# A change to a kernel

A Trainium2 kernel in Tile. Each change is traced through the code before it is run; then its result is given, and at the end why.

## The inputs

The reference program's inputs, by name, type and shape:

~~~text
x: float32 [1250, 512]
src: int32 [21250]
dst: int32 [21250]
edge_attr_64: float32 [21250, 64]
L0_gnn_Wq: float32 [512, 2048]
L0_gnn_bq: float32 [2048]
L0_gnn_Wk: float32 [512, 2048]
L0_gnn_bk: float32 [2048]
L0_gnn_Wv: float32 [512, 2048]
L0_gnn_bv: float32 [2048]
L0_gnn_Wskip: float32 [512, 2048]
L0_gnn_bskip: float32 [2048]
L0_gnn_Wlin: float32 [2048, 512]
L0_gnn_blin: float32 [512]
L0_gnn_gamma: float32 [512]
L0_gnn_beta: float32 [512]
L0_ffn_gate_w: float32 [4, 512]
L0_ffn_thr_w: float32 [1, 512]
L0_ffn_fc1_w: float32 [4, 512, 512]
L0_ffn_lora_A: float32 [4, 512, 16]
L0_ffn_lora_B: float32 [4, 16, 512]
L0_ffn_fc2_w: float32 [4, 512, 512]
L1_gnn_u: float32 [1, 16]
L1_gnn_W1: float32 [576, 1024]
L1_gnn_b1: float32 [1024]
L1_gnn_W2: float32 [1024, 512]
L1_gnn_b2: float32 [512]
L1_ffn_Wq: float32 [512, 512]
L1_ffn_bq: float32 [512]
L1_ffn_Wk: float32 [512, 512]
L1_ffn_bk: float32 [512]
L1_ffn_Wv: float32 [512, 512]
L1_ffn_bv: float32 [512]
L1_ffn_Wo: float32 [512, 512]
L1_ffn_bo: float32 [512]
L1_ffn_g1: float32 [512]
L1_ffn_beta1: float32 [512]
L1_ffn_g2: float32 [512]
L1_ffn_beta2: float32 [512]
L1_ffn_Wg: float32 [512, 8]
L1_ffn_bg: float32 [8]
L1_ffn_W1: float32 [8, 512, 256]
L1_ffn_b1: float32 [8, 256]
L1_ffn_W2: float32 [8, 256, 512]
L1_ffn_b2: float32 [8, 512]
~~~

## The kernel

This version passes the check below. Parts that the changes do not touch are left out, as marked.

~~~python
import math
from contextlib import ExitStack
import concourse.bass as bass
import concourse.tile as tile
from concourse import mybir
from concourse._compat import with_exitstack
from concourse.bass import ds
from concourse.masks import make_identity
F32 = mybir.dt.float32
F16 = mybir.dt.float16
I32 = mybir.dt.int32
AF = mybir.ActivationFunctionType
OP = mybir.AluOpType
AX = mybir.AxisListType
PSUM = bass.MemoryType.PSUM
DRAM = bass.MemoryType.DRAM
P = 128
N = 1250
D = 512
NB = 10
NP = NB * P
# ... lines 22 to 25 left out
WR = 16
NW = NP // WR
WC = 3
# ... lines 29 to 31 left out
NG = NW // 2
# ... lines 33 to 35 left out
BIG = 1e30
EPS = 1e-5
SA = 4.0
SW = 32.0
SP = 4096.0
# ... lines 41 to 46 left out
def body(ctx: ExitStack, tc: tile.TileContext, A, out, dbg=None):
# ... lines 48 to 51 left out
    dram = ctx.enter_context(tc.tile_pool(name="dram", bufs=1, space=DRAM))
    psum_es = ctx.enter_context(ExitStack())
    psum = psum_es.enter_context(tc.tile_pool(name="psum", bufs=2, space=PSUM))
    small = ctx.enter_context(tc.tile_pool(name="small", bufs=4))
    def bank(tag, name):
        return psum.tile([P, 512], F32, name=name, tag=tag, bufs=2)
    def split(hi, lo, src, scale):
        first = nc.scalar.activation(hi, src, AF.Copy, scale=float(scale))
        nc.vector.scalar_tensor_tensor(lo, src, float(scale), hi, op0=OP.mult, op1=OP.subtract)
        return first
# ... lines 62 to 68 left out
    def split_bias(hi, lo, src, bias):
        nc.scalar.activation(hi, src, AF.Identity, bias=bias)
        nc.vector.scalar_tensor_tensor(lo, src, bias, hi, op0=OP.add, op1=OP.subtract)
    def split_relu(hi, lo, src):
        nc.scalar.activation(hi, src, AF.Relu)
        nc.vector.scalar_tensor_tensor(lo, src, 0.0, hi, op0=OP.max, op1=OP.subtract)
    def mm3(ps, lh, ll, rh, rl, start, stop):
        nc.tensor.matmul(ps, lh, rh, start=start, stop=False)
        nc.tensor.matmul(ps, lh, rl, start=False, stop=False)
        nc.tensor.matmul(ps, ll, rh, start=False, stop=stop)
    minus_half = consts.tile([P, 1], F32)
    nc.vector.memset(minus_half, -0.5)
    def ln_stats(src, eps, tag, n=P):
        st = small.tile([P, 6], F32, name="st", tag=tag + "st")
        nc.vector.bn_stats(st[:n], src)
        mv = small.tile([P, 2], F32, name="mv", tag=tag + "mv")
        nc.vector.bn_aggr(mv[:n], st[:n])
        ve = small.tile([P, 1], F32, name="ve", tag=tag + "ve")
        nc.vector.tensor_scalar(ve[:n], mv[:n, 1:2], float(eps), None, op0=OP.add)
        rs = small.tile([P, 1], F32, name="rs", tag=tag + "rs")
        nc.gpsimd.tensor_tensor(rs[:n], ve[:n], minus_half[:n], op=OP.pow)
        return mv[:n, 0:1], rs[:n]
    def layernorm(dst, src, eps, tag, n=P):
        mu, rs = ln_stats(src, eps, tag, n)
        nc.vector.tensor_scalar(dst, src, mu, rs, op0=OP.subtract, op1=OP.mult)
    def norm_affine(dst, src, gamma, add, eps, tag, n=P, tmp=None):
        mu, rs = ln_stats(src, eps, tag, n)
        tmp = dst if tmp is None else tmp
        nc.vector.scalar_tensor_tensor(tmp, src, mu, gamma, op0=OP.subtract, op1=OP.mult)
        nc.vector.scalar_tensor_tensor(dst, tmp, rs, add, op0=OP.mult, op1=OP.add)
# ... lines 99 to 234 left out
    def fold(x, s, es):
# ... lines 236 to 239 left out
        tmp = wes.enter_context(tc.tile_pool(name="ftmp", bufs=1, side="right"))
        fes = wes.enter_context(ExitStack())
        one = fes.enter_context(tc.tile_pool(name="f1", bufs=1))
        two = fes.enter_context(tc.tile_pool(name="f2", bufs=2))
        man = wes.enter_context(ExitStack())
        man.enter_context(tc.manual_schedule())
        loaded, pieces = [], []
        live = Ctx()
        live.n = 0
# ... lines 249 to 258 left out
        def piece():
            assert not full()
            w, r, k, n, eye = loaded.pop(0)
            if w.t is None:
                w.t = spl.tile([P, 2, 4, D], F16, name="wspl", tag="spl")
                live.n += 1
            if eye:
                for q in range(n):
                    c = k + q
                    nc.vector.tensor_tensor(r[:, q, c * P:(c + 1) * P], r[:, q, c * P:(c + 1) * P], ident, op=OP.add)
            split(w.t[:, 0, k:k + n], w.t[:, 1, k:k + n], r[:, :n], SW)
            w.done = k + n
            ahead()
# ... lines 272 to 284 left out
        def columns():
# ... lines 286 to 291 left out
            bb = one.tile([P, 4, 4], F32, name="bb")
# ... lines 293 to 325 left out
        def norm_rows(b):
# ... lines 327 to 331 left out
            if b > 0:
                yr = two.tile([P, 2, D], F16, name="yr", bufs=3)
# ... lines 334 to 345 left out
        def vecs(w1, w2, h):
# ... lines 347 to 354 left out
            split(x.u[:, 0, :, h], x.u[:, 1, :, h], pb[:, 4:8], 1.0 / SA)
        UT = {}
        def alone(b):
            xt = s.xts[1 + b % 2]
            pr = bank("S", "pr")
# ... lines 360 to 362 left out
            nc.vector.scalar_tensor_tensor(ut, pr[:, :4], 1.0 / (SA * SW * math.sqrt(D)), x.cst, op0=OP.mult, op1=OP.add)
# ... lines 364 to 369 left out
        def rows(wl, h, brow):
            pb = bank("S", "pbr")
# ... lines 372 to 383 left out
        for k in range(4):
            for w, n in zip(qk[0], ("wqT", "wkT")):
                pieces.append((w, A[n], 0, k, 1, False))
# ... lines 387 to 396 left out
        next(ew)
# ... lines 398 to 401 left out
        def st():
            norm_stats(next(stats))
        def nr():
            norm_rows(next(norms))
        def ed():
            next(ew)
        def wi():
            next(wins)
# ... lines 410 to 413 left out
        for c, beside in enumerate(((st,), (ed, st), (columns,), (piece,))):
# ... lines 415 to 419 left out
        run(piece)
        for i in range(4):
            split(G[0][:, 0, i], G[0][:, 1, i], pgs[i], 1.0 / SW)
        vecs(*qk[0], 0)
        retire(*qk[0])
        beside = {1: ((piece, st), (piece, st), (piece, st), (piece, st), (st, st, st, norm_scales)),
                  2: ((wi, piece), (norm_shifts, piece, nr), (piece, nr, wi), (piece, nr), (nr, nr, ed)),
                  3: ((piece, nr), (piece, nr), (piece, nr), (piece, nr), (nr, nr, lora))}
        run(piece, piece, ed, wi, st)
# ... lines 429 to 453 left out
        split(cf[:, 0], cf[:, 1], pc[:64], 1.0 / SW)
# ... lines 455 to 460 left out
        nc.vector.tensor_scalar(brow, brow, SA * SW, None, op0=OP.mult)
        blocks = iter(range(NB))
        def more():
            if len(loaded) and not full():
                piece()
            b = next(blocks, None)
# ... lines 467 to 473 left out
        for q in range(4):
            s.tnext(q)
            piece()
        psk = [bank(t, "psk") for t in ("t", "t", "z", "z")]
        for h in range(4):
# ... lines 479 to 481 left out
            if h == 1:
                for g in range(2):
                    s.turn(g)
# ... lines 485 to 498 left out
        for i in range(4):
            split(x.sk[:, 0, i], x.sk[:, 1, i], psk[i], 1.0 / SW)
        split(x.brs[:, 0], x.brs[:, 1], brow, 1.0)
        wes.close()
    def counts(tmp, b, gsrc):
        cn = tmp.tile([P, 1], F32, name="cn")
        nc.vector.tensor_scalar(cn, gsrc[:, 2 * EA:], 1.0, None, op0=OP.max)
        nc.vector.reciprocal(cn, cn)
# ... lines 507 to 510 left out
        bb = slice(b * P, (b + 1) * P)
        nc.vector.tensor_tensor(gsrc[:, :EA], gsrc[:, :EA], gsrc[:, EA:2 * EA], op=OP.add)
        gh = tmp.tile([P, P], F16, name="gh")
        nc.scalar.activation(gh[:, :EA], gsrc[:, :EA], AF.Copy, scale=cn)
        nc.vector.scalar_tensor_tensor(gh[:, EA:], gsrc[:, :EA], cn, gh[:, :EA], op0=OP.mult, op1=OP.subtract)
        nc.sync.dma_start(ghd[bb, :], gh)
# ... lines 517 to 533 left out
    EPA = EPS * (SA * SW) ** 2
    def sparse(es, x):
# ... lines 536 to 539 left out
        U = one.tile([P, NG], F32, name="U")
# ... lines 541 to 545 left out
        TT = [one.tile([P, 2, 4, 8, WR, 4], F16, name="TT0")]
        xts = s.xts = [one.tile([P, 8, P], F16, name=f"xts{i}") for i in range(3)]
        XG = []
# ... lines 549 to 565 left out
        def load_u():
            uv = ud.rearrange("(g w d) h -> w (d h) g", w=2, d=WR)
            for w in range(2):
                nc.sync.dma_start(U[w * 64:w * 64 + 64], uv[w])
        def load_dst(b, slot=None):
# ... lines 571 to 579 left out
        def turn(g):
            nc.sync.dma_start_transpose(XT[g % 2].rearrange("p w c k e -> p (w c k) e"), XG[g % 4][:WP].rearrange("p w c n -> p (w c n)"))
        def tnext(q):
# ... lines 583 to 592 left out
            for m in range(4):
                h, j = divmod(4 * k + m, 4)
                src = ps[:, m * P:(m + 1) * P].rearrange("p (w d) -> p w d", d=WR)
                split_bias(t[:, 0, j, :, :, h], t[:, 1, j, :, :, h], src, TB[:, h, j:j + 1])
        def soft(g):
            t = TT[g // 4 % 2]
            ps = bank("S", "pS")
# ... lines 600 to 606 left out
            nc.vector.tensor_scalar(pe, DB[g % 2], rid[:, g:g + 1], -BIG, op0=OP.not_equal, op1=OP.mult)
            mx = small.tile([P, 1], F32, name="mx")
            nc.vector.tensor_tensor_reduce(pe, ps[:, :WE], pe, op0=OP.add, op1=OP.max, scale=1.0, scalar=-BIG, accum_out=mx)
            nm = small.tile([P, 1], F32, name="nm")
            nc.vector.tensor_scalar(nm, mx, -SC, 1e20, op0=OP.mult, op1=OP.min)
            eb = small.tile([P, 1], F32, name="eb")
            uu = U[:, g:g + 1]
            nc.vector.tensor_scalar(eb, nm, uu, uu, op0=OP.subtract, op1=OP.add)
            den = small.tile([P, 1], F32, name="den")
            nc.scalar.activation(pe, pe, AF.Exp, bias=eb, scale=SC, accum_out=den)
            rc = small.tile([P, 1], F32, name="rc")
            nc.vector.tensor_scalar(den, den, 1e-30, 1.0 / SP, op0=OP.max, op1=OP.mult)
            nc.vector.reciprocal(rc, den)
            p2 = ph
            pv = pe.rearrange("p (c e) -> p c e", c=WC)
            nc.scalar.activation(p2[:, 0, :, :WP], pv, AF.Copy, scale=rc)
            nc.vector.scalar_tensor_tensor(p2[:, 1, :, :WP], pv, rc, p2[:, 0, :, :WP], op0=OP.mult, op1=OP.subtract)
        def turn_p(g):
            nc.sync.dma_start_transpose(PTT[g % 2].rearrange("p a c n -> p (a c) n"), ph.rearrange("p a c n -> p (a c n)"))
        def loop():
            with ExitStack() as es:
                one = es.enter_context(tc.tile_pool(name="l1", bufs=1))
                two = es.enter_context(tc.tile_pool(name="l2", bufs=2))
                es.enter_context(tc.manual_schedule())
                XG.append(one.tile([P, 2, WC, 2 * D], F16, name="xg3"))
                TT.append(one.tile([P, 2, 4, 8, WR, 4], F16, name="TT1"))
# ... lines 633 to 635 left out
                def zgroup(g):
                    pt = PTT[g % 2]
                    ps = bank("z", "pz")
                    for c in range(WC):
                        for a, k in ((0, 0), (0, 1), (1, 0)):
                            for w in range(2):
                                ww = slice(w * 64, w * 64 + 64)
# ... lines 643 to 645 left out
                    split(ZR[g][:, 0], ZR[g][:, 1], ps, 1.0 / SP)
                def turn_z(g):
                    nc.sync.dma_start_transpose(ZT[g // 4 % 2][:, :, g % 4], ZR.pop(g).rearrange("p a n -> p (a n)"))
# ... lines 649 to 653 left out
                def outpart(b, h):
# ... lines 655 to 660 left out
                    if h == 3:
                        biases(ps, GT.pop(b), x.brs)
                        nc.gpsimd.tensor_tensor(FIN[b], FIN[b], bet, op=OP.add)
                def last(b):
                    ps, OUT[b] = PO.pop(b), FIN.pop(b)
                    norm_affine(OUT[b], ps, gam, OUT[b], EPA, "a", tmp=ps)
                def put(b):
                    nc.sync.dma_start(xad[b * P:(b + 1) * P, :], OUT.pop(b))
# ... lines 669 to 672 left out
                at = one.tile([P, AC, 2 * EA + 1], F16, name="at")
                nc.vector.memset(at[:, :, 2 * EA:], 1.0)
                WI, WA, RV, GT, OD = {}, {}, {}, {}, {}
                def attr_load(q):
# ... lines 677 to 680 left out
                    if k == 0:
                        RV[b] = nc.sync.value_load(x.sta[0:1, b:b + 1], min_val=0, max_val=E - w * P)
                        WI[b] = two.tile([P, AWIN[0]], I32, name="wi")
# ... lines 684 to 688 left out
                def attr_prep(q):
# ... lines 690 to 694 left out
                    if k == 0:
                        wf = two.tile([P, AWIN[0]], F32, name="wf")
                        nc.vector.tensor_scalar(wf[:, :w], WI[b][:, :w], float(-b * P), None, op0=OP.add)
                        WI[b] = wf
                    split(at[:, :n, :EA], at[:, :n, EA:2 * EA], WA[q][:, :n], SA)
# ... lines 700 to 702 left out
                def attrs(q):
# ... lines 704 to 707 left out
                    pg = bank("z", "pG")
                    for c in range(n):
                        nc.tensor.matmul(pg[:, :2 * EA + 1], OD[q][:, c], at[:, c], start=c == 0, stop=c == n - 1)
                    if k == 0:
                        GT[b] = one.tile([P, 2 * EA + 1], F32, name="gt")
                        nc.vector.tensor_copy(GT[b], pg[:, :2 * EA + 1])
                    else:
                        nc.vector.tensor_tensor(GT[b], GT[b], pg[:, :2 * EA + 1], op=OP.add)
# ... lines 716 to 721 left out
                for g in range(4 * NB + 6):
# ... lines 723 to 729 left out
                    if g + 2 < NG:
                        turn(g + 2)
# ... lines 732 to 742 left out
                    if k == 1 and 0 < b <= NB:
                        GT[b - 1] = turn_sel(two, GT[b - 1])
# ... lines 745 to 757 left out
        s.turn, s.tnext, s.soft, s.turn_p, s.loop = turn, tnext, soft, turn_p, loop
        return s
    def dense(x):
        with ExitStack() as es:
# ... lines 762 to 771 left out
            for b in range(NB):
# ... lines 773 to 775 left out
                def chunk(e0, k):
# ... lines 777 to 784 left out
                    split(at[:k, :EA], at[:k, EA:2 * EA], ca[:k], SA)
# ... lines 786 to 792 left out
                    for o, n in NSL:
                        ps = bank("S", "pF")
# ... lines 795 to 805 left out
                nc.vector.tensor_scalar(z, acc[:, :N], 0.0, -BIG, op0=OP.is_equal, op1=OP.mult)
                nc.scalar.activation(lt, acc[:, :N], AF.Ln, bias=tiny)
                nc.vector.scalar_tensor_tensor(lt, lt, 1.0 / SC, z, op0=OP.mult, op1=OP.add)
                nc.sync.dma_start(Ls[b * P:(b + 1) * P], lt)
                nc.sync.dma_start(Gs[b * P:(b + 1) * P], acc[:, N:])
        with ExitStack() as es:
            one = es.enter_context(tc.tile_pool(name="q1", bufs=1))
            two = es.enter_context(tc.tile_pool(name="q2", bufs=2))
            U = one.tile([P, NB, 4], F32, name="qU")
            nc.sync.dma_start(U, ud.rearrange("(b p) h -> p b h", p=P))
# ... lines 816 to 823 left out
            for h in range(4):
                for b in range(NB):
                    bb = slice(b * P, (b + 1) * P)
                    t = two.tile([P, 2, 4, P], F16, name="qT")
                    for j in range(4):
                        ps = bank("t", "qpT")
                        for c in range(4):
                            mm3(ps[:, :P], x.G[h][:, 0, c, j * P:(j + 1) * P], x.G[h][:, 1, c, j * P:(j + 1) * P],
                                xh[:, c, bb], xl[:, c, bb], c == 0, c == 3)
                        split_bias(t[:, 0, j], t[:, 1, j], ps[:, :P], x.TB[:, h, j:j + 1])
                    L = one.tile([P, N], F32, name="qL")
                    nc.sync.dma_start(L, Ls[bb])
                    m3 = small.tile([P, 3], F32, name="m3")
                    for k, (n0, n) in enumerate(NSL):
                        ps = bank("S", "qpS")
                        for j in range(4):
                            mm3(ps[:, :n], t[:, 0, j], t[:, 1, j], xh[:, j, n0:n0 + n], xl[:, j, n0:n0 + n], j == 0, j == 3)
                        nc.vector.tensor_tensor_reduce(L[:, n0:n0 + n], ps[:, :n], L[:, n0:n0 + n], op0=OP.add, op1=OP.max,
                                                       scale=1.0, scalar=-BIG, accum_out=m3[:, k:k + 1])
# ... lines 843 to 845 left out
                    nc.vector.tensor_scalar(nm, mx, -SC, 1e20, op0=OP.mult, op1=OP.min)
                    eb = small.tile([P, 1], F32, name="eb")
                    uu = U[:, b, h:h + 1]
                    nc.vector.tensor_scalar(eb, nm, uu, uu, op0=OP.subtract, op1=OP.add)
                    den = small.tile([P, 1], F32, name="den")
                    nc.scalar.activation(L, L, AF.Exp, bias=eb, scale=SC, accum_out=den)
                    rc = small.tile([P, 1], F32, name="rc")
                    nc.vector.tensor_scalar(den, den, 1e-30, 1.0 / SP, op0=OP.max, op1=OP.mult)
                    nc.vector.reciprocal(rc, den)
                    nc.scalar.activation(ph[:, 0, :N], L, AF.Copy, scale=rc)
                    nc.vector.scalar_tensor_tensor(ph[:, 1, :N], L, rc, ph[:, 0, :N], op0=OP.mult, op1=OP.subtract)
# ... lines 857 to 860 left out
                    for i in range(4):
                        xc = two.tile([P, NB, 2, P], F16, name="qxc")
# ... lines 863 to 868 left out
                        split(zt[:, 0, i], zt[:, 1, i], ps[:, :P], 1.0 / SP)
                    ps = bank("fo", "qpo")
                    for i in range(4):
                        if h == 0:
                            mm3(ps, xh[:, i, bb], xl[:, i, bb], x.sk[:, 0, i], x.sk[:, 1, i], i == 0, False)
                        mm3(ps, zt[:, 0, i], zt[:, 1, i], x.W[h][:, 0, i], x.W[h][:, 1, i], h > 0 and i == 0, i == 3 and h < 3)
                    acc = two.tile([P, D], F32, name="qacc")
                    if h > 0:
                        nc.sync.dma_start(acc, skd[bb, :])
                    if h == 3:
                        gt = two.tile([P, 2 * EA + 1], F32, name="qgt")
                        nc.sync.dma_start(gt, Gs[bb])
                        biases(ps, turn_sel(two, counts(two, b, gt)), x.brs)
                    if h == 0:
                        nc.scalar.activation(acc, ps, AF.Copy)
                    else:
                        nc.vector.tensor_tensor(acc, acc, ps, op=OP.add)
                    if h < 3:
                        nc.sync.dma_start(skd[bb, :], acc)
                    else:
                        xi = load_x(two, b, "qx")
                        nc.vector.tensor_tensor(xi, xi, bet, op=OP.add)
                        norm_affine(acc, acc, gam, xi, EPA, "a")
                        nc.sync.dma_start(xad[bb, :], acc)
# ... lines 893 to 896 left out
    late = ctx.enter_context(tc.tile_pool(name="late", bufs=1, side="right"))
# ... lines 898 to 900 left out
    yT = late.tile([P, 2, 4, NP], F16)
# ... lines 902 to 917 left out
    x4d = dram.tile([NP, D], F32, name="x4d")
    xcd = dram.tile([NP, D], F32, name="xcd")
    yd = dram.tile([NP, D], F32, name="yd")
    ymd = dram.tile([MT * P, D], F32, name="ymd")
    def load_w(pool, raws, name, src, nk, width, scale=SW, t=None, tag="rw"):
# ... lines 923 to 925 left out
        for k0 in range(0, nk, step):
# ... lines 927 to 930 left out
            if width > 512:
                for n0 in range(0, width, 512):
                    split(t[:, 0, k0, n0:n0 + 512], t[:, 1, k0, n0:n0 + 512], rr[:, 0, n0:n0 + 512], scale)
            else:
                w = 512 // width
                for k in range(k0, k1, w):
                    split(t[:, 0, k:k + w], t[:, 1, k:k + w], rr[:, k - k0:k - k0 + w], scale)
# ... lines 938 to 946 left out
    def rows2(pool, o, src, scale):
        q, n = o.shape[1], o.shape[2]
        r = pool.tile([q, n], F32, name="r2f", tag=f"r2f{q}_{n}")
        nc.sync.dma_start(r, src.rearrange("(q n) -> q n", n=n) if len(src.shape) == 1 else src)
        t = pool.tile([q, 2, n], F16, name="r2h", tag=f"r2h{q}_{n}")
        split(t[:, 0], t[:, 1], r, scale)
        for k in range(2):
            nc.sync.dma_start(o[k:k + 1], t[:, k])
    def norm_T(b, pool):
        y = pool.tile([P, D], F32, name="yn")
        layernorm(y, xs[:, b], EPS, "n")
        yr = pool.tile([P, 2, D], F16, name="yr")
        split(yr[:, 0], yr[:, 1], y, SA)
        nc.sync.dma_start_transpose(yT[:, :, :, b * P:(b + 1) * P].rearrange("p a k n -> p (a k) n"), yr.rearrange("p a n -> p (a n)"))
        return y
    def stage_b(es, raws, f1):
        one = es.enter_context(tc.tile_pool(name="b1", bufs=1))
        two = es.enter_context(tc.tile_pool(name="b2", bufs=2))
        sm = es.enter_context(tc.tile_pool(name="bsm", bufs=4))
# ... lines 966 to 968 left out
        split(gws[:, 0], gws[:, 1], gw, SW)
# ... lines 970 to 972 left out
        for e in range(4):
            split(las[:, e, :, 0], las[:, e, :, 1], la[:, e], SW)
        cf = one.tile([P, 2, D], F16, name="cf")
        nc.sync.dma_start(cf, cfd)
        norm_T(0, two)
        norm_T(1, two)
        for e in range(4):
            load_w(one, raws, "f1", A["fc1T"][e], 4, D, t=f1[e])
        def gate(b):
            bb = slice(b * P, (b + 1) * P)
            pg = bank("S", "pgt")
            for k in range(4):
                mm3(pg[:, :5], yT[:, 0, k, bb], yT[:, 1, k, bb], gws[:, 0, k], gws[:, 1, k], k == 0, k == 3)
            isc = 1.0 / (SA * SW)
            lg = sm.tile([P, 8], F32, name="lg")
            nc.vector.tensor_scalar(lg[:, :5], pg[:, :5], isc, None, op0=OP.mult)
            mx = sm.tile([P, 1], F32, name="gmx")
            nc.vector.tensor_reduce(mx, lg[:, :4], axis=AX.X, op=OP.max)
            nc.vector.tensor_scalar(lg[:, :4], lg[:, :4], mx, None, op0=OP.subtract)
            nc.vector.tensor_scalar(lg[:, 4:5], lg[:, 4:5], -1.0, 80.0, op0=OP.mult, op1=OP.min)
            ex = sm.tile([P, 8], F32, name="gex")
            nc.scalar.activation(ex[:, :5], lg[:, :5], AF.Exp)
            rr = sm.tile([P, 2], F32, name="grr")
            nc.vector.tensor_reduce(rr[:, 0:1], ex[:, :4], axis=AX.X, op=OP.add)
            nc.vector.tensor_scalar(rr[:, 1:2], ex[:, 4:5], 1.0, 4.0, op0=OP.add, op1=OP.mult)
            nc.vector.reciprocal(rr, rr)
            w = sm.tile([P, 4], F32, name="gw4")
            nc.vector.tensor_scalar(w, ex[:, :4], rr[:, 0:1], rr[:, 1:2], op0=OP.mult, op1=OP.subtract)
            nc.vector.tensor_scalar(w, w, 0.0, None, op0=OP.max)
            ws = sm.tile([P, 2], F32, name="gws2")
            nc.vector.tensor_reduce(ws[:, 0:1], w, axis=AX.X, op=OP.add)
            nc.vector.tensor_scalar(ws[:, 1:2], ws[:, 0:1], 0.0, None, op0=OP.is_equal)
            nc.vector.tensor_tensor(ws[:, 0:1], ws[:, 0:1], ws[:, 1:2], op=OP.add)
            nc.vector.reciprocal(ws[:, 0:1], ws[:, 0:1])
            nc.vector.tensor_scalar(w, w, ws[:, 0:1], 1.0 / (SA * SW * SW), op0=OP.mult, op1=OP.mult)
            return w
        for s in range(5):
            n0 = s * 256
            w2 = [gate(2 * s), gate(2 * s + 1)]
            for b in (2 * s + 2, 2 * s + 3):
                if b < NB:
                    norm_T(b, two)
            pls = [bank("z", "pl") for _ in range(2)]
            for e in range(4):
                hd = two.tile([P, 2, 4, 256], F16, name="hd")
                for m2 in range(2):
                    ps = bank("t", "ph")
                    for q in range(2):
                        m = 2 * m2 + q
                        for k in range(4):
                            mm3(ps[:, q * 256:(q + 1) * 256], f1[e][:, 0, k, m * P:(m + 1) * P], f1[e][:, 1, k, m * P:(m + 1) * P],
                                yT[:, 0, k, n0:n0 + 256], yT[:, 1, k, n0:n0 + 256], k == 0, k == 3)
                    split_relu(hd[:, 0, 2 * m2:2 * m2 + 2], hd[:, 1, 2 * m2:2 * m2 + 2], ps.rearrange("p (q n) -> p q n", q=2))
                for o in range(2):
                    oo = slice(o * P, (o + 1) * P)
# ... lines 1028 to 1033 left out
            for o in range(2):
                b = 2 * s + o
                pl = pls[o][:, :P].rearrange("p (e a r) -> p e a r", e=4, a=2)
                l1 = sm.tile([P, 4, 2, 16], F32, name="l1")
                nc.scalar.activation(l1, pl, AF.Copy)
                l2 = sm.tile([P, 4, 16], F32, name="l2")
                nc.vector.tensor_tensor(l2, l1[:, :, 0], l1[:, :, 1], op=OP.add)
                nc.vector.tensor_tensor(l2, l2, w2[o][:, :, None].to_broadcast([P, 4, 16]), op=OP.mult)
                l2f = l2.rearrange("p e r -> p (e r)")
                lh = sm.tile([P, P], F16, name="lh")
                split(lh[:, :64], lh[:, 64:], l2f, SA)
                pt = psum.tile([P, P], F16, name="ptl", tag="S")
                nc.tensor.transpose(pt, lh, ident)
                lT = sm.tile([P, P], F16, name="lT")
# ... lines 1048 to 1051 left out
                nc.vector.scalar_tensor_tensor(xs[:, b], po, 1.0 / (SA * SW), xs[:, b], op0=OP.mult, op1=OP.add)
    def stage_c(es, raws, b2):
        one = es.enter_context(tc.tile_pool(name="c1", bufs=1, side="right"))
        two = es.enter_context(tc.tile_pool(name="c2", bufs=2, side="right"))
# ... lines 1056 to 1067 left out
        nc.scalar.activation(wa, wr, AF.Copy, scale=SW)
        nc.vector.scalar_tensor_tensor(wbf[:EA], wr[:EA], SW, wa[:EA], op0=OP.mult, op1=OP.subtract)
        rows2(one, wb[EA:EA + 2], A["L1_gnn_b1"], SA * SW)
        w2 = load_w(one, raws, "w2", A["L1_gnn_W2"], 8, D)
        yield
        def prep(b):
            if b < NB:
                y = norm_T(b, two)
# ... lines 1076 to 1079 left out
        for s in range(5):
            n0 = s * 256
            prep(2 * s + 2)
            prep(2 * s + 3)
            h = two.tile([P, 2, 8, 256], F16, name="hc")
            for m2 in range(4):
                ps = bank("t", "phc")
                for q in range(2):
                    m = 2 * m2 + q
                    mm = slice(m * P, (m + 1) * P)
                    pq = ps[:, q * 256:(q + 1) * 256]
                    for k in range(4):
                        mm3(pq, w1[:, 0, k, mm], w1[:, 1, k, mm],
                            yT[:, 0, k, n0:n0 + 256], yT[:, 1, k, n0:n0 + 256], k == 0, False)
                    nc.tensor.matmul(pq, wa[:, mm], aggT[:, n0:n0 + 256], start=False, stop=False)
                    nc.tensor.matmul(pq, wb[:, m], agg2[:, n0:n0 + 256], start=False, stop=True)
                split_relu(h[:, 0, 2 * m2:2 * m2 + 2], h[:, 1, 2 * m2:2 * m2 + 2], ps.rearrange("p (q n) -> p q n", q=2))
            for o in range(2):
                b = 2 * s + o
                oo = slice(o * P, (o + 1) * P)
# ... lines 1100 to 1102 left out
                nc.vector.scalar_tensor_tensor(xs[:, b], po, 1.0 / (SA * SW * SW), xs[:, b], op0=OP.mult, op1=OP.add)
                nc.sync.dma_start(xcd[b * P:(b + 1) * P, :], xs[:, b])
                nc.sync.dma_start(yd[b * P:(b + 1) * P, :], norm_T(b, two))
    def attn_weights(pool, raws, ctxT):
        wv = load_w(None, raws, "Wv", A["L1_ffn_Wv"], 4, D, t=ctxT[:, :, :, :D])
        wqk = []
        for n in ("Wq", "Wk"):
            wqk.append(load_w(pool, raws, n, A["L1_ffn_" + n], 4, D))
        bv = pool.tile([2, 1, D], F16, name="bv")
        rows2(pool, bv, A["L1_ffn_bv"], SA * SW)
        rows2(pool, bo, A["L1_ffn_bo"], SA * SW)
        return wqk, wv, bv
    def attention(dl, weights, bqk, vhl, ctxT):
        wqk, wv, bv = weights
        with ExitStack() as es:
            qk = es.enter_context(tc.tile_pool(name="atqk", bufs=2, side="right"))
            big = es.enter_context(tc.tile_pool(name="atbig", bufs=5, side="right"))
            at = es.enter_context(tc.tile_pool(name="at1", bufs=1, side="right"))
            sm = es.enter_context(tc.tile_pool(name="dsm", bufs=4, side="right"))
            ps3 = es.enter_context(tc.tile_pool(name="psd", bufs=2, space=PSUM))
            es.enter_context(tc.manual_schedule())
            ph = [at.tile([P, 2, NP], F16, name=f"dph{i}") for i in range(4)]
            for t in ph:
                nc.gpsimd.memset(t[:, :, N:], 0.0)
            PTD = [[at.tile([P, 2, NB, 256], F16, name=f"ptd{e}{i}") for i in range(2)] for e in range(2)]
            KS = ((0, 512), (512, 512), (1024, N - 1024))
            HV = [slice(0, 64), slice(64, P)]
            scale = 0.125 / (SA * SW) ** 2
            units = [(hp, b) for hp in range(4) for b in range(NB)]
            NU = len(units)
            QN, KN, QS, KH, ST, PJ = {}, {}, {}, {}, {}, {}
            LG, PE, MN, DEN, RC, AV = {}, {}, {}, {}, {}, {}
            def piece(hp, v, s):
                if s == 0:
                    if v == 0:
                        QN[hp] = qk.tile([P, NP], F16, name="qn")
                        QS[hp] = qk.tile([P, 2, NP], F16, name="qs")
                        ST[hp, v] = qk.tile([P, NP], F16, name="ql", bufs=1)
                    else:
                        KN[hp] = qk.tile([P, NP], F16, name="kn")
                        KH[hp] = qk.tile([P, 2, NP], F16, name="kh2")
                        ST[hp, v] = qk.tile([P, NP], F16, name="kh", bufs=1)
                nn = slice(s * 256, s * 256 + 256)
                mm = slice(hp * P, (hp + 1) * P)
# ... lines 1147 to 1157 stand in the diff
                        for k in range(2):
                            if v == 0:
                                nc.sync.dma_start(QS[hp][HV[k], e], (QN[hp], st)[k][HV[e]])
                            else:
                                nc.sync.dma_start(KH[hp][HV[k], e], st[HV[e]])
            def value(b):
                bb = slice(b * P, (b + 1) * P)
                ps = AV[b] = ps3.tile([P, D], F32, name="pv", tag="m")
                for k in range(4):
                    mm3(ps, yT[:, 0, k, bb], yT[:, 1, k, bb], wv[:, 0, k], wv[:, 1, k], k == 0, False)
                nc.tensor.matmul(ps, ones2, bv[:, 0], start=False, stop=True)
            def value_split(b):
                split(vhl[:, b, :, 0], vhl[:, b, :, 1], AV.pop(b).rearrange("p (h d) -> p h d", h=8), 1.0 / SW)
            def logits(t, e):
                if t >= NU:
                    return
                hp, b = units[t]
                bb = slice(b * P, (b + 1) * P)
                ps = LG[t, e] = ps3.tile([P, 3 * D], F32, name="pS", tag="S")
                for n0, n in KS:
                    nc.tensor.matmul(ps[:, n0:n0 + n], QS[hp][:, e, bb], KH[hp][:, e, n0:n0 + n], start=True, stop=False)
                if e == 1:
                    for n0, n in KS:
                        for i in range(2):
                            nc.tensor.matmul(LG[t, i][:, n0:n0 + n], QN[hp][HV[i], bb], KN[hp][HV[i], n0:n0 + n], start=False, stop=True)
            def evac(t, e):
                if t >= NU:
                    return
                if e == 0:
                    MN[t] = sm.tile([P, 2], F32, name="dmn")
                pe = PE[t, e] = big.tile([P, N], F32, name="pe", tag="pe")
                nc.vector.tensor_scalar(pe, LG.pop((t, e))[:, :N], -scale, None, op0=OP.mult, op1=OP.min, accum_out=MN[t][:, e:e + 1])
            def expo(t, e):
                if t >= NU:
                    return
                if e == 0:
# ... lines 1194 to 1205 stand in the diff
                pe, p2 = PE[t, e], ph[t % 2 * 2 + e]
                nc.scalar.activation(p2[:, 0, :N] if direct(t, e) else pe, pe, AF.Copy, scale=RC[t][:, e:e + 1])
            def low(t, e):
                pe, p2 = PE.pop((t, e)), ph[t % 2 * 2 + e]
                if direct(t, e):
                    nc.vector.scalar_tensor_tensor(p2[:, 1, :N], pe, RC[t][:, e:e + 1], p2[:, 0, :N], op0=OP.mult, op1=OP.subtract)
                else:
                    nc.vector.tensor_copy(p2[:, 0, :N], pe)
                    nc.gpsimd.tensor_tensor(p2[:, 1, :N], pe, p2[:, 0, :N], op=OP.subtract)
            def turn(t, e):
                if t < 0:
                    return
                o = t % 2
                nc.sync.dma_start_transpose(PTD[e][t // 2 % 2][:, :, :, o * P:(o + 1) * P].rearrange("p a c n -> p (a c) n"),
                                            ph[t % 2 * 2 + e].rearrange("p a n -> p (a n)"))
            def av(p, half):
                if half == 0:
                    AV[p] = ps3.tile([P, D], F32, name="pav", tag="m")
                ps, hp = AV[p], p // 5
                for c in range(5 * half, 5 * half + 5):
                    n = rows_of(c)
                    for a, k in ((0, 0), (0, 1), (1, 0)):
# ... lines 1228 to 1246 stand in the diff
            vals = iter(range(4, NB))
            for e in range(2):
                logits(0, e)
            for e in range(2):
# ... lines 1251 to 1323 stand in the diff
        sm = es.enter_context(tc.tile_pool(name="aosm", bufs=4))
        wo = one.tile([P, 2, 4, D], F16, name="wo")
        for k in range(2):
# ... lines 1327 to 1351 stand in the diff
            nc.vector.scalar_tensor_tensor(lg, pg[:, :8], 1.0 / (SA * SW), bg, op0=OP.mult, op1=OP.add)
            m8 = sm.tile([P, 8], F32, name="m8")
            nc.vector.max(m8, lg)
            i8 = sm.tile([P, 8], mybir.dt.uint32, name="i8")
            nc.vector.max_index(i8, m8, lg)
# ... lines 1357 to 1363 stand in the diff
            w1 = wp.tile([P, 8, 2, 4, 256], F16, name="mw1")
            w2 = wp.tile([P, 8, 2, 2, D], F16, name="mw2")
            for e in range(8):
                nc.scalar.dma_start(w1[:, e].rearrange("p a k n -> p (a k n)"), m1d[e])
            for e in range(8):
                nc.scalar.dma_start(w2[:, e].rearrange("p a k n -> p (a k n)"), m2d[e])
            mo = es.enter_context(tc.tile_pool(name="mo1", bufs=1, reuse_waits="tile"))
            two = es.enter_context(tc.tile_pool(name="mo2", bufs=2, reuse_waits="tile"))
            pm = es.enter_context(tc.tile_pool(name="psm", bufs=2, space=PSUM))
            ones = mo.tile([P, P], F16, name="ones")
            nc.vector.memset(ones, 1.0)
            lower = mo.tile([P, P], F16, name="lower")
            nc.vector.memset(lower, -1.0)
            nc.gpsimd.affine_select(out=lower, in_=lower, pattern=[[-1, P]], compare_op=OP.is_ge, fill=0.0,
                                    base=0, channel_multiplier=1)
            ioi = mo.tile([P, 2, P], I32, name="ioi")
            nc.gpsimd.iota(ioi[:, 0], pattern=[[1, P]], base=0, channel_multiplier=0)
            nc.gpsimd.iota(ioi[:, 1], pattern=[[P, P]], base=0, channel_multiplier=1)
            io = mo.tile([P, P], F16, name="io")
            nc.vector.tensor_copy(io, ioi[:, 0])
            tof = mo.tile([P, MT], F32, name="tof")
            nc.vector.tensor_scalar(tof, ioi[:, 0, :MT], float(P), None, op0=OP.mult)
            tok = mo.tile([P, NB], F16, name="tok")
            nc.vector.memset(tok, 0.0)
            for b in range(NB):
                n = rows_of(b)
                nc.vector.tensor_copy(tok[:n, b:b + 1], ioi[:n, 1, b:b + 1])
            pR = pm.tile([P, D], F32, name="pR", tag="y")
            for b in range(NB):
                nc.tensor.matmul(pR[:, 8 * b:8 * NB + 8].rearrange("p (b e) -> p b e", e=8), ones,
                                 OH[:, b:b + 1].to_broadcast([P, NB + 1 - b, 8]), start=b == 0, stop=False)
# ... lines 1395 to 1404 left out
            nc.vector.tensor_scalar(off, sc[:, 3, 7:], float(P), None, op0=OP.mult)
            sm8 = mo.tile([P, NB, 8], F32, name="sm8")
            nc.vector.tensor_tensor(sm8, pR[:, :8 * NB].rearrange("p (b e) -> p b e", e=8), off[:, None, :8].to_broadcast([P, NB, 8]), op=OP.add)
            nc.vector.tensor_tensor(sm8, sm8, OH, op=OP.mult)
# ... lines 1409 to 1411 left out
            nc.vector.tensor_tensor(srel, slf[:, None, :].to_broadcast([P, MT, NB]), tof[:, :, None].to_broadcast([P, MT, NB]), op=OP.subtract)
            slot = mo.tile([P, NB], I32, name="slot")
# ... lines 1414 to 1423 left out
            rows2(mo, b2r, A["L1_ffn_b2"], SA * SW)
# ... lines 1425 to 1429 left out
            def fetch(t):
                pk = pm.tile([P, D], F32, name="pk", tag="k")
                oh = two.tile([P, NB, P], F16, name="oh")
# ... lines 1433 to 1435 left out
                ix = two.tile([P, 1], I32, name="ix", bufs=4)
                nc.vector.tensor_copy(ix, pk[:, 0:1])
                xg = two.tile([P, 2 * D], F16, name="xmg", bufs=3)
                nc.gpsimd.indirect_dma_start(out=xg, out_offset=None, in_=x4r[:, :],
                                             in_offset=bass.IndirectOffsetOnAxis(ap=ix, axis=0))
                XT[t] = two.tile([P, 8, P], F16, name="xmt", bufs=3)
                nc.sync.dma_start_transpose(XT[t], xg)
                ev = nc.vector.value_load(ei[0:1, t:t + 1], min_val=0, max_val=7)
                wt = two.tile([P, 2, 2048], F16, name="wmt")
# ... lines 1445 to 1447 left out
            def tile_(t):
# ... lines 1449 to 1454 left out
                hf = two.tile([P, 2, P], F32, name="hf")
                hh = two.tile([P, 2, 2, P], F16, name="hh")
                for m in range(2):
                    for k in range(4):
                        mm = slice(m * P, (m + 1) * P)
                        mm3(ps[:, m * P:(m + 1) * P], v1[:, 0, k, mm], v1[:, 1, k, mm], xt[:, k], xt[:, 4 + k], k == 0, k == 3)
                    nc.scalar.activation(hf[:, m], ps[:, m * P:(m + 1) * P], AF.Gelu, bias=b1[:, ds(ea, 1), m], scale=1.0 / (SA * SW))
                split(hh[:, 0], hh[:, 1], hf, SA)
# ... lines 1463 to 1466 left out
                y = two.tile([P, D], F32, name="ym")
                nc.scalar.activation(y, py, AF.Copy, scale=1.0 / (SA * SW))
# ... lines 1469 to 1477 left out
            nc.scalar.dma_start(x4, x4d.rearrange("(b p) n -> p b n", p=P))
            for b in range(NB):
                n = rows_of(b)
                yg = two.tile([P, D], F32, name="yg", bufs=4)
                nc.gpsimd.indirect_dma_start(out=yg[:n], out_offset=None, in_=ymd[:, :],
                                             in_offset=bass.IndirectOffsetOnAxis(ap=slot[:n, b:b + 1], axis=0))
                t = two.tile([P, D], F32, name="mt", bufs=4)
                nc.gpsimd.tensor_tensor(t[:n], yg[:n], x4[:n, b], op=OP.add)
                norm_affine(t[:n], t[:n], g2[:n], xs[:n, b], EPS, "n", n)
# ... lines 1487 to 1492 left out
    def advance(gen):
        next(gen, None)
# ... lines 1495 to 1500 left out
    split(wgs[:, 0], wgs[:, 1], wg, SW)
# ... lines 1502 to 1505 left out
    bqk = late.tile([P, 2, 4], F32)
    nc.sync.dma_start(bqk, A["bqkcols"])
    nc.scalar.activation(bqk, bqk, AF.Copy, scale=SA * SW)
# ... lines 1509 to 1524 left out
    vp = vs.enter_context(tc.tile_pool(name="dvhl", bufs=1))
    vhl = vp.tile([P, NB, 8, 2, 64], F16, name="vhl")
    ctxT = vp.tile([P, 2, 4, NP], F16, name="ctxT")
    dl = ExitStack()
    weights = attn_weights(dl.enter_context(tc.tile_pool(name="dwqk", bufs=1)), raws, ctxT)
# ... lines 1530 to 1539 left out
    attention(dl, weights, bqk, vhl, ctxT)
    vs.close()
    if "x4" in dbg:
        for b in range(NB):
            nc.sync.dma_start(dbg["x4"][b * P:(b + 1) * P], x4d[b * P:(b + 1) * P, :])
# ... lines 1545 to 1582 left out
~~~

## The check

Each version is built for the chip and then run in the instruction-level simulator with its race detector on. The run must end, and the outputs must be finite and agree with the reference within bounds. A version can fail by a data race, a semaphore race, a deadlock, NaN or inf, wrong values, a read of memory that it has not written, or a refusal by the build. The simulator fills memory that was never written with NaN and refuses most reads of bytes that still belong to an earlier tile. Tile gives a tile its slot at its first write; tiles of one tag take their slots in the order in which the code first writes them, while other ready work may be reordered; a deadlock over slots is found when the kernel is built. The race detector takes semaphore waits and drains, with what follows from them, as order. Queue order serves between TensorE's matmuls and transposes, except in the row-tile case below; on another engine it does not order a compute instruction's write after an earlier compute instruction's read, whatever the distance. It also counts as data races, when nothing orders them, two engines on one PSUM bank and 32-partition quadrant, reads included; two matmuls from different row tiles of one tiling mode into one bank and quadrant; and two Pool instructions in which different Q7 cores both read or both write the same 16 partitions, the cores being counted from each operand's start partition. A wait on an engine's compute instruction covers its earlier compute instructions. Most reads of SBUF or PSUM bytes last written under another tensor's name are refused, padding included.

## Change 1, to the kernel above

~~~diff
--- before.py
+++ after.py
@@ -1147,11 +1147,14 @@
                 ps = PJ[hp, v, s] = ps3.tile([P, D], F32, name="pq", tag="m")
                 for k in range(4):
                     mm3(ps[:, :256], wqk[v][:, 0, k, mm], wqk[v][:, 1, k, mm], yT[:, 0, k, nn], yT[:, 1, k, nn], k == 0, k == 3)
-            def piece_split(hp, v, s):
+            def piece_hi(hp, v, s):
                 nn = slice(s * 256, s * 256 + 256)
-                ps = PJ.pop((hp, v, s))
+                hi = QN[hp] if v == 0 else ST[hp, v]
+                nc.scalar.activation(hi[:, nn], PJ[hp, v, s][:, :256], AF.Identity, bias=bqk[:, v, hp:hp + 1])
+            def piece_lo(hp, v, s):
+                nn = slice(s * 256, s * 256 + 256)
                 hi, lo = (QN[hp], ST[hp, v]) if v == 0 else (ST[hp, v], KN[hp])
-                split_bias(hi[:, nn], lo[:, nn], ps[:, :256], bqk[:, v, hp:hp + 1])
+                nc.vector.scalar_tensor_tensor(lo[:, nn], PJ.pop((hp, v, s))[:, :256], bqk[:, v, hp:hp + 1], hi[:, nn], op0=OP.add, op1=OP.subtract)
                 if s == 4:
                     st = ST.pop((hp, v))
                     for e in range(2):
@@ -1194,12 +1197,14 @@
                     DEN[t] = sm.tile([P, 2], F32, name="dden")
                 pe = PE[t, e]
                 nc.scalar.activation(pe, pe, AF.Exp, bias=MN[t][:, e:e + 1], scale=-1.0, accum_out=DEN[t][:, e:e + 1])
-            def recip(t):
+            def recip(t, e):
                 if t >= NU:
                     return
-                RC[t] = sm.tile([P, 2], F32, name="drc")
-                nc.vector.tensor_scalar(DEN[t], DEN[t], 1.0 / SP, None, op0=OP.mult)
-                nc.vector.reciprocal(RC[t], DEN[t])
+                if e == 0:
+                    RC[t] = sm.tile([P, 2], F32, name="drc")
+                d, r = DEN[t][:, e:e + 1], RC[t][:, e:e + 1]
+                nc.vector.tensor_scalar(d, d, 1.0 / SP, None, op0=OP.mult)
+                nc.vector.reciprocal(r, d)
             def direct(t, e):
                 return t >= NU - 1 or (e == 0 and t % 2 == 0)
             def norm(t, e):
@@ -1228,19 +1233,23 @@
                         for e in range(2):
                             nc.tensor.matmul(ps[HV[e], :256], vhl[:n, c, 2 * hp + e, a], PTD[e][p % 2][:n, k, c],
                                              start=c == 0 and a == 0 and k == 0, stop=c == NB - 1 and a == 1)
-            def av_split(p):
+            def av_hi(p):
                 hp, n0 = p // 5, p % 5 * 256
-                split(ctxT[:, 0, hp, n0:n0 + 256], ctxT[:, 1, hp, n0:n0 + 256], AV.pop(p)[:, :256], 1.0 / SP)
-            for s in range(4):
-                for v in range(2):
-                    piece(0, v, s)
-                    piece_split(0, v, s)
+                nc.scalar.activation(ctxT[:, 0, hp, n0:n0 + 256], AV[p][:, :256], AF.Copy, scale=1.0 / SP)
+            def av_lo(p):
+                hp, n0 = p // 5, p % 5 * 256
+                nc.vector.scalar_tensor_tensor(ctxT[:, 1, hp, n0:n0 + 256], AV.pop(p)[:, :256], 1.0 / SP, ctxT[:, 0, hp, n0:n0 + 256],
+                                               op0=OP.mult, op1=OP.subtract)
+            def pieces_now(*qs):
+                for q in qs:
+                    piece(*q)
+                    piece_hi(*q)
+                    piece_lo(*q)
+            pieces_now(*[(0, v, s) for s in range(4) for v in range(2)])
             for b in range(2):
                 value(b)
                 value_split(b)
-            for v in range(2):
-                piece(0, v, 4)
-                piece_split(0, v, 4)
+            pieces_now(*[(0, v, 4) for v in range(2)])
             for b in range(2, 4):
                 value(b)
                 value_split(b)
@@ -1251,73 +1260,92 @@
                 evac(0, e)
                 expo(0, e)
                 logits(1, e)
-            recip(0)
+            for e in range(2):
+                recip(0, e)
             todo = iter([(hp, v, s) for hp in range(1, 4) for v in range(2) for s in range(5)])
             count = {3: 2, 4: 3, 5: 2, 6: 3}
             for u in (9, 19):
                 count.update({u: 1, u + 1: 1, u + 2: 1, u + 3: 2, u + 4: 1, u + 5: 2, u + 6: 1, u + 7: 1})
-            late_split = []
+            his, los = [], []
+            def split_hi():
+                while his:
+                    f, g, q = his.pop(0)
+                    f(*q)
+                    los.append((g, q))
+            def split_lo():
+                while los:
+                    g, q = los.pop(0)
+                    g(*q)
             fin = None
-            fins = []
-            def pieces():
-                n = count.get(t, 0)
-                if n:
-                    count[t] = n - 1
-                    if len(late_split) == 1:
-                        splits()
-                    q = next(todo)
-                    piece(*q)
-                    late_split.append(q)
-            def splits():
-                while late_split:
-                    piece_split(*late_split.pop(0))
+            plan = {}
+            for b in range(8):
+                t0 = 35 + b
+                for k, dt in (("mm", 0), ("u", 1), ("y", 2), ("gate", 4)):
+                    plan.setdefault(t0 + dt, []).append((k, b))
             for t in range(NU + 4):
                 odd = t % 2
                 p1, p2 = (t - 3) // 2, (t - 4) // 2
                 if t == 28:
-                    splits()
+                    split_hi()
+                    split_lo()
                     dl.close()
-                    fin, gate = attn_out(es, ctxT, ps3)
+                    fin = attn_out(es, ctxT, ps3)
                 if not odd and 0 <= p2 < 20:
                     av(p2, 1)
-                if odd:
-                    pieces()
+                    his.append((av_hi, av_lo, (p2,)))
                 if t < NU:
                     norm(t, 0)
                 evac(t + 1, 0)
                 expo(t + 1, 0)
+                split_lo()
                 logits(t + 2, 0)
+                if odd and count.get(t, 0):
+                    q = next(todo)
+                    piece(*q)
+                    his.append((piece_hi, piece_lo, q))
+                    count[t] -= 1
                 if t < NU:
                     norm(t, 1)
                 evac(t + 1, 1)
-                splits()
-                if not odd and 0 <= p2 < 20:
-                    av_split(p2)
-                    if p2 >= 15:
-                        fins += [2 * (p2 - 15), 2 * (p2 - 15) + 1]
+                recip(t + 1, 0)
                 expo(t + 1, 1)
+                split_hi()
                 logits(t + 2, 1)
-                turn(t - 1, 1) if t <= NU else None
+                if t <= NU:
+                    turn(t - 1, 1)
                 for e in range(2):
                     if t < NU:
                         low(t, e)
-                recip(t + 1)
+                recip(t + 1, 1)
                 if t < NU:
                     turn(t, 0)
+                for k, b in plan.get(t, ()):
+                    fin[k](b)
                 if odd and 0 <= p1 < 20:
                     av(p1, 0)
-                while count.get(t, 0):
-                    pieces()
+                for _ in range(count.get(t, 0)):
+                    if t < 7 or _:
+                        split_hi()
+                        split_lo()
+                    q = next(todo)
+                    piece(*q)
+                    his.append((piece_hi, piece_lo, q))
                 if t < 3:
                     for b in (next(vals), next(vals)):
                         value(b)
                         value_split(b)
-                if fins and t >= 35:
-                    fin(fins.pop(0))
-            for b in fins:
-                fin(b)
-            for b in range(NB):
-                gate(b)
+            split_hi()
+            split_lo()
+            for b in (8, 9):
+                fin["mm"](b)
+            for b in (8, 9):
+                fin["u"](b)
+            for t in range(NU + 4, NU + 8):
+                for k, b in plan.get(t, ()):
+                    fin[k](b)
+            for k in ("y", "gate"):
+                for b in (8, 9):
+                    fin[k](b)
     def attn_out(es, ctxT, ps3):
         two = es.enter_context(tc.tile_pool(name="ao2", bufs=2))
         one = es.enter_context(tc.tile_pool(name="ao1", bufs=1))
@@ -1327,25 +1355,33 @@
             nc.scalar.dma_start(wo[:, :, 2 * k:2 * k + 2].rearrange("p a k n -> p a (k n)"), wod[:, k])
         g1 = row_bcast(one, "g1", A["L1_ffn_g1"], D)
         be1 = row_bcast(one, "be1", A["L1_ffn_beta1"], D)
-        def fin(b):
+        U, PW = {}, {}
+        def fin_mm(b):
             bb = slice(b * P, (b + 1) * P)
-            u = two.tile([P, D], F32, name="u")
-            nc.sync.dma_start(u, yd[bb, :])
-            ps = ps3.tile([P, D], F32, name="pwo", tag="m")
+            U[b] = two.tile([P, D], F32, name="u")
+            nc.sync.dma_start(U[b], yd[bb, :])
+            ps = PW[b] = ps3.tile([P, D], F32, name="pwo", tag="m")
             for k in range(4):
                 mm3(ps, ctxT[:, 0, k, bb], ctxT[:, 1, k, bb], wo[:, 0, k], wo[:, 1, k], k == 0, False)
             nc.tensor.matmul(ps, ones2, bo[:, 0], start=False, stop=True)
-            nc.vector.scalar_tensor_tensor(u, ps, 1.0 / (SA * SW), u, op0=OP.mult, op1=OP.add)
-            norm_affine(u, u, g1, be1, EPS, "n")
-            nc.sync.dma_start(x4d[bb, :], u)
+        def fin_u(b):
+            u = U[b]
+            nc.vector.scalar_tensor_tensor(u, PW.pop(b), 1.0 / (SA * SW), u, op0=OP.mult, op1=OP.add)
+            U[b] = u, ln_stats(u, EPS, "n")
+        def fin_y(b):
+            bb = slice(b * P, (b + 1) * P)
+            u, (mu, rs) = U.pop(b)
+            nc.vector.scalar_tensor_tensor(u, u, mu, g1, op0=OP.subtract, op1=OP.mult)
+            nc.vector.scalar_tensor_tensor(u, u, rs, be1, op0=OP.mult, op1=OP.add)
             yr = two.tile([P, 2, D], F16, name="yr")
             split(yr[:, 0], yr[:, 1], u, SA)
+            nc.sync.dma_start_transpose(yT[:, :, :, bb].rearrange("p a k n -> p (a k) n"), yr.rearrange("p a n -> p (a n)"))
             nc.sync.dma_start(x4r[bb, :], yr.rearrange("p a n -> p (a n)"))
-            nc.sync.dma_start_transpose(yT[:, :, :, bb].rearrange("p a k n -> p (a k) n"), yr.rearrange("p a n -> p (a n)"))
+            nc.sync.dma_start(x4d[bb, :], u)
         def gate(b):
             bb = slice(b * P, (b + 1) * P)
             n = rows_of(b)
-            pg = ps3.tile([P, D], F32, name="pgl", tag="m")
+            pg = ps3.tile([P, 3 * D], F32, name="pgl", tag="S")
             for k in range(4):
                 mm3(pg[:, :8], yT[:, 0, k, bb], yT[:, 1, k, bb], wgs[:, 0, k], wgs[:, 1, k], k == 0, k == 3)
             lg = sm.tile([P, 8], F32, name="mlg")
@@ -1357,7 +1393,7 @@
             i8f = sm.tile([P, 1], F32, name="i8f")
             nc.vector.tensor_copy(i8f, i8[:, 0:1])
             nc.vector.tensor_scalar(OH[:n, b], io8[:n], i8f[:n], None, op0=OP.is_equal)
-        return fin, gate
+        return {"mm": fin_mm, "u": fin_u, "y": fin_y, "gate": gate}
     def moe():
         with ExitStack() as es:
             wp = es.enter_context(tc.tile_pool(name="mow", bufs=1, side="right", reuse_waits="tile"))
~~~

### Trace

1. Hunks, in order.
 - `piece_split` becomes `piece_hi` (ScalarE) and `piece_lo` (VectorE): PSUM tag "m" (2 slots), QN/KN, ST, QS/KH.
 - `recip(t)` becomes `recip(t, e)`: columns of DEN and RC.
 - `av_split` becomes `av_hi`/`av_lo`: tag "m", ctxT. `pieces_now` replaces the opening loops.
 - The main loop gets queues `his`/`los`, a `plan` for the output stage, and a tail after the loop.
 - `attn_out`: `fin` is cut into `fin_mm`, `fin_u`, `fin_y`; tiles "u" and "yr" from `ao2` (bufs=2); stats from `small` (bufs=4); DRAM x4d, x4r; yT. `gate` moves to tag "S" as [P, 3*D]. A dict is returned.

2. `piece_hi` and `piece_lo`. For v=0, hi goes to `QN[hp]` and lo to `ST[hp, v]`; for v=1, hi to ST and lo to KN. `ST.pop` still runs only at s == 4, inside the low half, after hi and lo are chosen and after the hi half of s=4 was queued earlier. The operands are those of `split_bias`: one PSUM tensor, one [P,1] scalar and one SBUF tensor, which is legal on VectorE. lo reads hi, so ScalarE and VectorE are ordered on that bank by a dependency. Closed.

3. `recip(t, e)`. `recip(t + 1, 0)` follows `expo(t + 1, 0)`, which writes `DEN[t][:, 0:1]`; `recip(t + 1, 1)` follows `expo(t + 1, 1)`. RC is made at e == 0. `norm(t, 0)` in the next trip reads column 0, already written. Before the loop both columns of unit 0 are done. Closed.

4. Count of pieces: 2+3+2+3 = 10, and each of u = 9, 19 adds 1+1+1+2+1+2+1+1 = 10. The total of 30 matches `todo` (3·2·5). In an odd trip one piece goes early and `count[t] -= 1` leaves the rest.

5. Tag "m", two slots, first trips.
 - t=3: q0, `split_hi`, av(0,0), then `split_lo` frees q0 and q1 follows. Live: AV0, q1.
 - t=4: `his` = [q1, av0]; both halves are done, then q2, q3, q4, with a flush before each. `his` = [q4].
 - t=5: `split_lo` finds `los` empty. q5 is written; `split_hi` runs q4 and q5; `av(1, 0)` then needs a third slot, while the low halves come in the later `if t < 7 or _` flush.
 Is this a cycle? The PE queue stops at av(1,0). The flush's VectorE instructions stand behind low(5, e) and recip(6, 1), none of which needs a PE instruction at or after av(1,0). With each engine in its own order the low halves run, and the PE continues. Only a builder that demands the release earlier in code order would refuse here; the printed lines do not settle that.

6. Middle trips. At t=10 q11 is written; at t=11 q12, `split_hi`, then av(4,0) asks for a third slot. The low halves of q11 and q12 come at t=12 after `evac(13, 0)`, which needs logits(13,0) and the second half of logits(13,1), both issued on the PE at t=11 before av(4,0). No cycle by engine order. t=13 and t=15 repeat it, and u=19 has the same parity.

7. Are QS/KH written before they are read? q9's lo runs in `split_lo` at t=8, before `logits(10, 0)`. q19 is at t=16, hi at 17, lo at 18, before logits(20, 0). q29 is at t=26, hi at 27, lo in the flush at t == 28, before `dl.close()` and logits(30, 0). Closed by the place of `split_lo()` ahead of `logits(t + 2, 0)`.

8. ctxT before `fin_mm`. Block b needs p = 15 + b//2. av(15,1) is at t=34, its hi at 34, its lo at 35; mm 0 is in `plan[35]`, after `split_lo`. mm 2 is at 37, with p=16's lo at 37. For b=8, 9, p=19's lo is at t=43, inside the loop (range ends at 43). Closed.

9. Tag "m" in the output stage. t=35: PW0, AV16. t=36: the list is u 0, mm 1, so PW0 is freed before PW1. t=37: AV16 freed, then y 0, u 1, mm 2, then AV17. At most two are live. Tail: AV19 is freed at 43 and PW7 by u 7 at 43, then mm 8 and mm 9 take both slots. Closed.

10. Gate on tag "S": the last logits are at t=37, the last evac of unit 39 at t=38, the first gate at t=39. The free slots suffice, and each gate's readers follow it. yT for block 0 was rewritten by y 0 at t=37. Closed.

11. Tile "u": `U[b] = two.tile([P, D], F32, name="u")`, from `ao2` with bufs=2. It lives from mm(b) to the x4d store in y(b), two trips later.
 - In the loop, plan[37] = y 0, u 1, mm 2: y 0 stands before U[2]'s first write. U[0] and U[1] hold the two slots, and U[0]'s last access is ahead of the load of U[2]. It fits.
 - At the end, b=7 has t0 = 42: mm 7 in trip 42, u 7 in trip 43, y 7 at 44. The loop is `range(NU + 4)`, ending at 43, so y 7 falls to `for t in range(NU + 4, NU + 8)`.
 - Before that loop the tail runs `fin["mm"](8)`, `fin["mm"](9)`, `fin["u"](8)`, `fin["u"](9)`.

12. Slots there. After t=43, y 6 is issued and U[6] can be freed; U[7] is live. mm 8 loads U[8] into the other slot. mm 9 issues `nc.sync.dma_start(U[b], yd[bb, :])` for b=9: a third tile, which needs U[7]'s slot. U[7] is last read by the x4d store in y 7 and by its VectorE and `split` instructions.
 - SP queue: the load of U[9] stands ahead of y 7's transpose and stores, including `nc.sync.dma_start(x4d[bb, :], u)`. That store must finish before the slot is free, and it is behind the load that waits for the slot.
 - VectorE queue: `fin_u(9)` reads U[9] and stands ahead of y 7's two `scalar_tensor_tensor`, which would finish U[7].
 Either queue closes a cycle.

13. Could ready work be reordered out of this? The region is under `es.enter_context(tc.manual_schedule())`, which covers the tail as well; its name says the written order is kept. With free reordering y 7 could overtake the load, so the finding rests on that written order. Nor is there more room: `u` carries no `bufs=` of its own.

14. Remaining: the statistics `mv` and `rs` for 7, 8, 9 use three of four slots. "yr" is used and stored within one y. x4r and x4d are written once per block before `moe`. No fault there.

15. Weighing. The certain fault in written order is the "u" pool in the tail: U[9] waits for U[7], whose last users come after U[9]'s load on SP and after u 9 on VectorE. The third "m" tile at t=5 also leans on a release written later, but per-engine order resolves it; a stricter builder would also end it in a slot deadlock. No race or unwritten read was found ahead of it. The forecast is a deadlock over slots, found at the build.

Verdict before the run: it deadlocks (chance of passing: 8 in 100).

### Result

The version deadlocked.

~~~text
DeadlockException: Deadlock detected!
Tile u_29653 (needed by I-29654, InstDMACopy from kernel.py::1362) is waiting for a slot of tag 'u' (without tag= or offset=, a tile's tag is its name) of pool 'ao2' (bufs=2); all of that tag's slots are held by u_29581, u_29637.
If the tiles on a line above must be live at the same time, raise bufs= for their tag or give some of them another tag.
  line 1615, in kernel: with _tile.TileContext(nc) as tc:
~~~

## Trying a fix

Steps 11 and 12 found this fault. Line 1362 is the load in `fin_mm`; u_29653 is U[9], and the holders u_29581 and u_29637 are U[7] and U[8], both kept because y 7 is written after mm 9. A repair must write y 7 ahead of that load; extending `plan` to blocks 8 and 9 does so.

~~~diff
--- before.py
+++ after.py
@@ -1279,5 +1279,5 @@
             fin = None
             plan = {}
-            for b in range(8):
+            for b in range(NB):
                 t0 = 35 + b
                 for k, dt in (("mm", 0), ("u", 1), ("y", 2), ("gate", 4)):
@@ -1337,13 +1337,6 @@
             split_hi()
             split_lo()
-            for b in (8, 9):
-                fin["mm"](b)
-            for b in (8, 9):
-                fin["u"](b)
-            for t in range(NU + 4, NU + 8):
+            for t in range(NU + 4, NU + 9):
                 for k, b in plan.get(t, ()):
-                    fin[k](b)
-            for k in ("y", "gate"):
-                for b in (8, 9):
                     fin[k](b)
     def attn_out(es, ctxT, ps3):
~~~

Every trip now lists gate b-4, y b-2, u b-1, mm b, so two slots of "u" suffice. Block 8's product falls in trip 43, after p=19's low half and u 7, so tag "m" also keeps within two. Gate 9 lands at 48, inside `range(NU + 4, NU + 9)`. No space is added. What remains is a fault in the simulation, which the build's refusal kept from showing; nothing in the printed order points to one. Chance of passing: 87 in 100.

The patched version passed the check.

The run confirms that writing y 7 before mm 9 cures the fault; the patched version was not run on a chip. It gives up the tail's adjacent mm 8 and mm 9. "Every trip now lists" all four stages is false: only trips 39 to 44 do. "both kept because y 7 is written after mm 9" fits U[7]; U[8] awaits y 8. "A repair must write y 7 ahead of that load" is too strict: a third slot for "u", the `bufs=` that the message suggests, would also break this wait. It would take more space, and the printed lines do not settle whether there is room.

## Why change 1 failed

The deciding rule, that a slot waits for its holder's release, comes from the message. Under `tc.manual_schedule()`, with each queue in its written order, the x4d store that ends U[7]'s use stands behind U[9]'s load on SP, so U[7]'s release cannot come first.

Before the change, `fin(b)` ran from load to store in one call, so a later block's load never stood ahead of an earlier block's store.

On a chip. The build stops while the instructions are being ordered, so no program exists and nothing reaches a chip.

The trace in hindsight. The forecast was right, and by the real cause, found in steps 11 and 12. No step that decides the case fails.

Step 13 leaned on the name of `manual_schedule()`; the deadlock fits the written order it assumed.

Steps 5 and 15 left open whether the builder accepts a third "m" tile whose release is written later, as at trips 5 and 11. The patched version keeps those lines and builds, so this is no slot deadlock.

To carry over. When a per-block routine is split into stages run over a schedule, count the live tiles of each tag at the loop's end, where leftover stages are issued by separate code, as well as in the steady trips. Where each queue keeps its written order, the wait closes on itself if every slot of the tag is held and each holder's last use, or something that this use needs, stands on some queue behind the waiting first write or behind an instruction that needs it. A release that is only written later, on a queue that does not wait for that write, is no deadlock if nothing that the holder's last use needs waits for that write either.
